# A change to a kernel

A Trainium2 kernel in raw Bass. Each change is traced through the code before it is run; then its result is given, and at the end why.

## The inputs

From the reference program:

~~~python
kernel_name = 'mk_adaln_d1_jaxref_r4_cf851a'
_drawn_inputs = setup_inputs
def setup_inputs(seed: int=0):
    np.random.seed(seed)
    _w = jnp.asarray
    def _L0_attn_setup():
        import jax, jax.numpy as jnp
        import numpy as np
        B, SQ, H = (2, 512, 512)
        NH = 16
        HN = H // NH
        key = jax.random.key(seed)
        ks = jax.random.split(key, 6)
        query = jax.random.normal(ks[0], (B, SQ, H), dtype=jnp.float32)
        k_in = jax.random.normal(ks[1], (B, SQ, H), dtype=jnp.float32)
        v_in = jax.random.normal(ks[2], (B, SQ, H), dtype=jnp.float32)
        Wqkv = jax.random.normal(ks[3], (3 * H, H), dtype=jnp.float32) * (1.0 / np.sqrt(H))
        Wproj = jax.random.normal(ks[4], (H, H), dtype=jnp.float32) * (1.0 / np.sqrt(H))
        bproj = jnp.zeros((H,), dtype=jnp.float32)
        return {'query': query, 'key': k_in, 'value': v_in, 'Wqkv': Wqkv, 'Wproj': Wproj, 'bproj': bproj}
    _L0_attn_in = _L0_attn_setup()
    def _L0_ffn_setup():
        import jax, jax.numpy as jnp
        import numpy as np
        B, S, D, H = (4, 512, 512, 2048)
        def fwht(x):
            orig_shape = x.shape
            n = orig_shape[-1]
            x = x.reshape(-1, n)
            h = 1
            while h < n:
                xb = x.reshape(-1, n // (2 * h), 2, h)
                a = xb[:, :, 0, :]
                b = xb[:, :, 1, :]
                x = jnp.stack([a + b, a - b], axis=2).reshape(-1, n)
                h *= 2
            scale = jnp.asarray(1.0 / np.sqrt(n), dtype=x.dtype)
            return (x * scale).reshape(orig_shape)
        key = jax.random.key(seed)
        kx, k1, k2, k3 = jax.random.split(key, 4)
        x = jax.random.normal(kx, (B, S, D), dtype=jnp.float32)
        W1 = jax.random.normal(k1, (H, D), dtype=jnp.float32) * (1.0 / np.sqrt(D))
        W2 = jax.random.normal(k2, (D, H), dtype=jnp.float32) * (1.0 / np.sqrt(H))
        W3 = jax.random.normal(k3, (H, D), dtype=jnp.float32) * (1.0 / np.sqrt(D))
        return {'x': x, 'W1': W1, 'W2': W2, 'W3': W3}
    _L0_ffn_in = _L0_ffn_setup()
    _L0_c = _w((lambda *s: np.random.randn(*s).astype(np.float32) * 0.05)(2, 512))
    _L0_wmod = _w((lambda *s: np.random.randn(*s).astype(np.float32) * 0.05)(512, 6 * 512) * 512 ** (-0.5))
    _d = {'L0_attn_query': _L0_attn_in['query'], 'L0_attn_key': _L0_attn_in['key'], 'L0_attn_value': _L0_attn_in['value'], 'L0_attn_Wqkv': _L0_attn_in['Wqkv'], 'L0_attn_Wproj': _L0_attn_in['Wproj'], 'L0_attn_bproj': _L0_attn_in['bproj'], 'L0_ffn_W1': _L0_ffn_in['W1'], 'L0_ffn_W2': _L0_ffn_in['W2'], 'L0_ffn_W3': _L0_ffn_in['W3'], 'L0_c': _L0_c, 'L0_wmod': _L0_wmod}
    _x0 = _d['L0_attn_query']
    _d['L0_attn_query'] = jax.random.normal(jax.random.fold_in(jax.random.key(seed), 1), (2, 2048, 512), dtype=_x0.dtype)
    del _x0
    return _d
def setup_inputs(seed=0):
    import zlib
    import numpy as np
    out = dict(_drawn_inputs(seed))
    spreads = {'L0_attn_bproj': (0.0, 1.191)}
    factors = {'L0_attn_Wqkv': 3.951, 'L0_attn_Wproj': 3.93}
    for name, (base, spread) in spreads.items():
        noise = np.random.default_rng([zlib.crc32(name.encode()), seed]).standard_normal(out[name].shape)
        drawn = base * np.exp(spread * noise) if base else spread * noise
        out[name] = jnp.asarray(drawn.astype(out[name].dtype))
    for name, factor in factors.items():
        out[name] = (out[name] * factor).astype(out[name].dtype)
    return out
~~~

## The kernel

This version passes the check below. Parts that the changes do not touch are left out, as marked.

~~~python
from contextlib import ExitStack
import concourse.bass as bass
from concourse import mybir
ALU = mybir.AluOpType
ACT = mybir.ActivationFunctionType
X = mybir.AxisListType.X
F32 = mybir.dt.float32
F32R = mybir.dt.float32r
P = 128
B, S, D = 2, 2048, 512
NH, HD = 16, 32
HID = 2048
DC = D // P
HC = HID // P
TK = 4
TOK = TK * P
ST = S // TOK
TILES = B * ST
HEADS = B * NH
KT = S // P
QJ = S // TOK
EPS = 1e-5
HI, LO = 0, 1
# ... lines 24 to 29 left out
    last = None
# ... lines 31 to 38 left out
def prepare(nc, ins, keep, scratch):
    ident, wqk, wv, wp, shift, scale1 = (keep[k] for k in ("ident", "wqk", "wv", "wp", "shift", "scale1"))
    NAT, FULL, OB, BANKS, PIECES, STAGES = 4, 4, 4, 6, 4, 4
# ... lines 42 to 49 left out
    def act_reads(n):
        kind, _, c = jobs[n]
        return {"w2": 1 - c % 2, "rows": 2, "turn": len(SHIFTS), "had": 1 - c % 2}[kind]
    def dve_reads(n):
        kind, _, c = jobs[n]
# ... lines 55 to 59 left out
    with ExitStack() as ctx:
        def sb(name, shape, dt=F32):
            return ctx.enter_context(nc.sbuf_tensor(name, shape, dt))
        def sem(name):
            return ctx.enter_context(nc.semaphore(name))
# ... lines 65 to 80 left out
        ps = ctx.enter_context(nc.psum_tensor("ps_prep", [P, BANKS, D], F32))
# ... lines 82 to 110 left out
        with nc.Block() as block:
            @block.sync
            def _(sp):
# ... lines 114 to 117 left out
                def load_rows(m):
# ... lines 119 to 123 left out
                    else:
                        src = ins["wqkv"].rearrange("(j h t d) n -> j t h d n", h=TK, t=3, d=HD)
# ... lines 126 to 136 left out
                sp.dma_start(bpb[:, :], ins["bproj"].partition_broadcast(2 * HD)).then_inc(const_in, 16)
# ... lines 138 to 196 left out
            def _(act):
                for n in range(0, HC, 2):
                    act.wait_ge(job_pe, n + 1)
                    act.activation(w2a[:, n, :], ps[:, n % BANKS, :], ACT.Copy).then_inc(job_act, 1)
# ... lines 201 to 203 left out
                for r, n in enumerate(row_jobs):
                    src = ps[:, n % BANKS, :]
                    act.wait_ge(job_pe, n + 1)
                    act.activation(target(n)[HI], by_chunk(src), ACT.Copy).then_inc(job_act, 1)
                    if r >= FULL:
                        act.wait_ge(row_low, r - FULL + 1)
                    act.activation(full[:, r % FULL, :], src, ACT.Copy).then_inc(job_act, 1)
                act.wait_ge(mod_mm, DC)
                act.activation(mod[:, :], pmod[:, 0, :], ACT.Copy).then_inc(mod_read, 1)
                act.activation(graw[:, :], pmod[0:2 * HD, 1, :], ACT.Copy).then_inc(mod_read, 1)
                act.wait_ge(job_pe, turn_job + 1)
                for g, x in enumerate(SHIFTS):
                    src = by_chunk(ps[:, turn_job % BANKS, :])[:, :, g * HD:g * HD + B]
                    scale = x in (CA, CB)
                    dst = (scale1 if scale else shift)[:, x, :].rearrange("p (c b) -> p c b", b=B)
                    if scale:
                        act.activation(dst, src, ACT.Identity, bias=one[:, 0:1]).then_inc(job_act, 1)
                    else:
                        act.activation(dst, src, ACT.Copy).then_inc(job_act, 1)
# ... lines 223 to 228 left out
            def _(dve):
# ... lines 230 to 234 left out
                def butterfly(m):
                    stage, minus = m // 2, m % 2
                    h = 1 << stage
                    src, dst = (w2a[:, :, :].rearrange("p c n -> p (c n)"), w2b[:, :])
                    if stage % 2:
                        src, dst = dst, src
                    src = src.rearrange("p (n t w) -> p t n w", t=2, w=h * D)
                    dst = dst.rearrange("p (n t w) -> p t n w", t=2, w=h * D)
                    if m:
                        dve.wait_ge(fly, m)
                    dve.tensor_tensor(dst[:, minus], src[:, 0], src[:, 1],
                                      ALU.subtract if minus else ALU.add).then_inc(fly, 1)
# ... lines 247 to 263 left out
                dve.tensor_tensor(gbias[:, :], gain[:, :], bpb[:, :], ALU.mult).then_inc(gains_done, 1)
                for j in range(1, HC, 2):
                    transformed(dve, j)
                    dve.tensor_scalar(ob[:, j % OB, :], ps[:, (first_had + j) % BANKS, :], HID ** -0.5, None,
                                      ALU.mult).then_inc(job_dve, 1)
# ... lines 269 to 292 left out
def norm_stats(dve, chain, rooted, t, x, st, mv, dev, rstd, nmr):
    base = LINKS * t
    for k in range(TK):
        last = dve.bn_stats(st[:, k, :], x[:, k, :])
# ... lines 297 to 300 left out
        last = dve.bn_aggr(mv[:, k, :], st[:, k, :])
    last.then_inc(chain, 1)
    dve.wait_ge(chain, base + 2)
    dve.tensor_scalar(dev, mv[:, :, 1], EPS, None, ALU.add).then_inc(chain, 1)
# ... lines 305 to 308 left out
def project_qkv(nc, ins, keep, scratch):
    ident, wqk, wv, shift, scale1 = (keep[k] for k in ("ident", "wqk", "wv", "shift", "scale1"))
# ... lines 311 to 315 left out
    BANKS = 4
    OB = 4
    with ExitStack() as ctx:
        def sb(name, shape, dt=F32):
            return ctx.enter_context(nc.sbuf_tensor(name, shape, dt))
        def sem(name):
            return ctx.enter_context(nc.semaphore(name))
# ... lines 323 to 328 left out
        ps = ctx.enter_context(nc.psum_tensor("ps_qkv", [P, BANKS, TOK], F32))
        pt = ctx.enter_context(nc.psum_tensor("ps_ht", [P, DC, TOK], F32))
# ... lines 331 to 340 left out
        with nc.Block() as block:
            @block.sync
            def _(sp):
# ... lines 344 to 346 left out
                def store(s, b):
                    for j in range(NQK):
                        sp.wait_ge(out_lo, NJ * (2 * s + b) + j + 1)
                        dst = scratch["q" if j < 4 else "k"]
                        r0 = b * NH * HD + (j % 4) * P
                        sp.dma_start(dst[:, r0:r0 + P, bass.ds(s * TOK, TOK)].rearrange("l r n -> r l n"),
                                     raw(ob[:, j % OB, :, :])).then_inc(ob_out[j % OB], 16)
                    sp.wait_ge(out_hi, NJ * (2 * s + b + 1))
                    sp.dma_start(scratch["v"][b * NH:(b + 1) * NH, :, bass.ds(s * TK * HD, TK * HD)].rearrange(
# ... lines 356 to 368 left out
            def _(pe):
                def turn(s, b, fresh=False):
# ... lines 371 to 375 left out
                    for c in range(DC):
                        for k in range(TK):
                            last = pe.transpose(pt[:, c, k * P:(k + 1) * P], xn[:, b, k, c * P:(c + 1) * P],
                                                ident[:, :])
# ... lines 380 to 397 left out
                def tile(s, b, nxt, fresh=False):
                    for j in range(NJ):
                        results(s, b, j, fresh)
                        if j == MID and nxt:
                            turn(*nxt)
                turn(0, 0, True)
# ... lines 404 to 411 left out
            def _(act):
# ... lines 413 to 423 left out
                def high_parts(s, b, fresh=False):
# ... lines 425 to 427 left out
                    for c in range(DC):
                        act.wait_ge(turned, DC * t + c + 1)
                        act.activation(ht[:, b, HI, c, :], pt[:, c, :], ACT.Identity,
                                       bias=shift[:, SA, B * c + b:B * c + b + 1],
                                       scale=scale1[:, CA, B * c + b:B * c + b + 1]).then_inc(h_hi, 1)
                def tile(s, b, nxt, fresh=False):
                    if nxt:
                        normalise(*nxt, fresh and b == 0)
                    for j in range(NJ):
                        n = NJ * (2 * s + b) + j
                        act.wait_ge(mm, n + 1)
                        if j < NQK:
                            if not (fresh and b == 0 and j < OB):
                                act.wait_ge(ob_out[j % OB], 16 * (2 * (2 * s + b) + j // OB))
                            act.activation(ob[:, j % OB, HI, :], ps[:, j % BANKS, :], ACT.Copy).then_inc(out_hi, 1)
                        else:
                            if j == NQK and not fresh:
                                act.wait_ge(v_out[b], 16 * s)
                            act.activation(vst[:, b, :, j - NQK, :],
                                           ps[:, j % BANKS, :].rearrange("p (h d) -> p h d", h=NH),
                                           ACT.Copy).then_inc(out_hi, 1)
# ... lines 449 to 460 left out
            def _(dve):
# ... lines 462 to 468 left out
                def low_parts(s, b, fresh=False):
                    t = 2 * s + b
                    for c in range(DC):
                        dve.wait_ge(h_hi, DC * t + c + 1)
                        dve.tensor_scalar(full[:, c, :], pt[:, c, :], scale1[:, CA, B * c + b:B * c + b + 1],
                                          shift[:, SA, B * c + b:B * c + b + 1], ALU.mult,
                                          ALU.add).then_inc(h_full, 1)
                    for c in range(DC):
                        dve.wait_ge(h_full, DC * t + c + 1)
                        dve.tensor_tensor(ht[:, b, LO, c, :], full[:, c, :], ht[:, b, HI, c, :],
                                          ALU.subtract).then_inc(h_lo, 1)
                def tile(s, b, nxt, fresh=False):
                    if nxt:
                        measure(*nxt, fresh and b == 0)
                    for j in range(NJ):
                        n = NJ * (2 * s + b) + j
                        dve.wait_ge(out_hi, n + 1)
                        if j < NQK:
                            dve.tensor_tensor(ob[:, j % OB, LO, :], ps[:, j % BANKS, :], ob[:, j % OB, HI, :],
                                              ALU.subtract).then_inc(out_lo, 1)
                        else:
                            dve.wait_ge(out_lo, n)
                            dve.memset(mark[:, :], 0.0).then_inc(out_lo, 1)
                        if j == MID + 1 and nxt:
                            low_parts(*nxt)
                low_parts(0, 0)
                tile(0, 0, (0, 1), True)
                tile(0, 1, (1, 0), True)
                with dve.Fori(1, ST - 1) as s:
                    tile(s, 0, (s, 1))
                    tile(s, 1, (s + 1, 0))
                tile(ST - 1, 0, (ST - 1, 1))
                tile(ST - 1, 1, None)
SLOTS, RING = 4, 8
NM = KT * QJ
# ... lines 504 to 518 stand in the diff
        for i, k in enumerate(g):
            n += i > 0
            if k == kt:
                return n + (i == 0)
    raise ValueError(kt)
def bursts(last):
    own = [[] for _ in range(PAIRS)]
# ... lines 526 to 554 stand in the diff
        def sem(name):
            return ctx.enter_context(nc.semaphore(name))
        qst = sb("qst", [KR + 2, SLOTS, S], F32R)
# ... lines 558 to 564 stand in the diff
        recc = sb("recc", [P, 2, KT])
        mxp = sb("mxp", [P, 2, KT, QJ])
        mx = sb("mx", [P, 2, KT])
        mrow = sb("mrow", [KT, 2, P], F32R)
        ones = sb("ones", [P, HD])
# ... lines 570 to 576 stand in the diff
        scores = sem("b_scores")
        exp_done = sem("b_exp_done")
        mm_max = sem("b_mm_max")
        mx_done = sem("b_mx_done")
        mx_all = sem("b_mx_all")
        mx_turned = sem("b_mx_turned")
        m_split = sem("b_m_split")
# ... lines 584 to 589 stand in the diff
        sum_out = [sem(f"b_sum_out{i}") for i in range(2)]
        out_done = [sem(f"b_out_done{i}") for i in range(2)]
        sums_in = sem("b_sums_in")
        inverted = sem("b_inverted")
        rec_out = [sem(f"b_rec_out{i}") for i in range(2)]
        def heads(eng, step):
            for r in range(SLOTS):
                step(r, 0, r)
            with eng.Fori(1, HEADS // SLOTS - 1) as i:
                for r in range(SLOTS):
                    step(i * SLOTS + r, i, r)
            i = HEADS // SLOTS - 1
            for r in range(SLOTS):
                step(i * SLOTS + r, i, r)
        def exists(g):
# ... lines 605 to 616 stand in the diff
                def load(g, slot):
                    rows = bass.ds(g * HD, HD)
                    q, k = scratch["q"], scratch["k"]
                    for r, part in enumerate((HI, LO, HI)):
                        sp.dma_start(raw(qst[r * HD:(r + 1) * HD, slot, :]), q[part, rows, :]).then_inc(loaded[slot], 16)
                    for r, part in enumerate((HI, HI, LO)):
                        sp.dma_start(raw(kst[r * HD:(r + 1) * HD, slot, :]), k[part, rows, :]).then_inc(loaded[slot], 16)
                    sp.dma_start(v[:, slot, :, :].rearrange("p k d -> p (k d)"),
                                 scratch["v"][bass.ds(g, 1)].rearrange("o p n -> (o p) n")).then_inc(loaded[slot], 16)
                def max_row(g, slot):
                    sp.wait_ge(m_split, 2 * (g + 1))
                    for part in (HI, LO):
                        r = KR + part
                        sp.dma_start(raw(qst[r:r + 1, slot, :]).rearrange("o (t n) -> o t n", t=KT),
                                     raw(mrow[:, part, :])).then_inc(m_row, 16)
                def store_ctx(g, par, pair):
                    sp.wait_ge(ctx_read, g + 1)
                    for j in range(QJ):
                        sp.dma_start(scratch["ctx"][par, bass.ds(pair * HD, HD), j * TOK:(j + 1) * TOK],
                                     ctxo[j * HD:(j + 1) * HD, par, :]).then_inc(out_done[par], 16)
                def store_sum(g, par):
                    sp.wait_ge(sum_read, g + 1)
                    sp.dma_start(scratch["sum"][bass.ds(g, 1), :].rearrange("o (j n) -> (o j) n", j=QJ),
                                 sumo[0:P:HD, par, :]).then_inc(sum_out[par], 16)
                def fetch_sum(g, par, nth):
                    sp.wait_ge(sum_out[par], 16 * nth)
                    sp.dma_start(sumc[:, par, :], scratch["sum"][bass.ds(g, 1), :].rearrange(
                        "o (p n) -> (o p) n", p=P)).then_inc(sums_in, 16)
                def store_rec(g, par):
                    sp.wait_ge(inverted, g + 1)
                    sp.dma_start(scratch["rec"][bass.ds(g, 1), :].rearrange("o (p n) -> (o p) n", p=P),
                                 recc[:, par, :]).then_inc(rec_out[par], 16)
                def step(g, i, r):
                    par = (r - 1) % 2
                    if exists(g - 1):
                        if exists(g + 3):
# ... lines 653 to 672 stand in the diff
                sp.wait_ge(rec_out[0], 16 * HEADS // 2)
                sp.wait_ge(rec_out[1], 16 * (HEADS // 2 - 1))
            @block.tensor
            def _(pe):
                def maximum(h, slot, u, bank):
                    qt, kc = u // QJ, u % QJ
                    pe.matmul(pmax[:, bank, :], qst[0:KR, slot, qt * P:(qt + 1) * P],
# ... lines 680 to 705 stand in the diff
                    kt, j = n // QJ, n % QJ
                    if n == 0:
                        pe.wait_ge(m_row, 32 * (g + 1))
                    if n >= ER:
                        pe.wait_ge(exp_done, NM * g + n - ER + 1)
                    elif exists(g - 1):
                        pe.wait_ge(exp_done, NM * g + (0 if r == 0 else n - ER + 1))
                    pe.matmul(pexp[:, score_bank(r, n), :], kst[:, r, kt * P:(kt + 1) * P],
                              qst[:, r, j * TOK:(j + 1) * TOK], start=True, stop=True).then_inc(scores, 1)
                def weigh(g, slot, kt):
                    pe.wait_ge(exp_done, NM * g + QJ * (kt + 1))
                    if kt == 0 and exists(g - 1):
                        pe.wait_ge(ctx_read, g)
                    for j in range(QJ):
# ... lines 720 to 745 stand in the diff
                        pe.wait_ge(loaded[(r + 1) % SLOTS], LOADS * (i + 1 + (r + 1) // SLOTS))
                    for b in range(PAIRS):
                        if b == PAIRS - EARLY // 8 and exists(g + 2):
                            pe.wait_ge(loaded[(r + 2) % SLOTS], LOADS * (i + 1 + (r + 2) // SLOTS))
                        m = q = 8 * b
                        for x in ORDER:
                            if x == "M":
                                ahead(g, r, m)
                                m += 1
                            else:
# ... lines 756 to 762 stand in the diff
                    if u >= MR:
                        pe.wait_ge(mx_done, u - MR + 1)
                    maximum(0, 0, u, u % MR)
                for n in range(NM):
                    if n == NM - EARLY:
                        pe.wait_ge(loaded[1], LOADS)
                    ahead(-1, -1, n)
# ... lines 770 to 776 stand in the diff
                    kt, j = n // QJ, n % QJ
                    if j == 0:
# ... lines 779 to 786 stand in the diff
                    act.activation(prob[:, kt % RING, j * TOK:(j + 1) * TOK], pexp[:, score_bank(r, n), :],
                                   ACT.Exp, scale=SCALE).then_inc(exp_done, 1)
                def read_ctx(g, i, r):
                    par = r % 2
                    if exists(g - 2):
                        act.wait_ge(out_done[par], OUTS * (2 * i + r // 2))
                    act.wait_ge(pv_done, KT * (g + 1))
                    act.activation(ctxo[:, par, :], pctx[:, :], ACT.Copy).then_inc(ctx_read, 1)
                def read_sum(g, i, r):
                    par = r % 2
# ... lines 797 to 806 stand in the diff
                            exp(g, r, n)
                        if exists(g - 1):
# ... lines 809 to 815 stand in the diff
                read_sum(LAST, HEADS // SLOTS - 1, SLOTS - 1)
            @block.vector
            def _(dve):
                dve.memset(ones[:, :], 1.0).then_inc(ones_set, 1)
                def reduce(count, u, par, bank):
                    dve.wait_ge(mm_max, count)
                    dve.tensor_reduce(mxp[:, par, u // QJ, u % QJ:u % QJ + 1], pmax[:, bank, :], X,
                                      ALU.max).then_inc(mx_done, 1)
                def rows_max(h, par):
                    dve.wait_ge(mx_done, NM * (h + 1))
                    dve.tensor_reduce(mx[:, par, :], mxp[:, par, :, :], X, ALU.max).then_inc(mx_all, 1)
                def split_max(h):
# ... lines 828 to 836 stand in the diff
                    dve.wait_ge(sums_in, 16 * (g + 1))
                    if exists(g - 2):
                        dve.wait_ge(rec_out[par], 16 * (2 * i + r // 2))
# ... lines 840 to 853 stand in the diff
                            split_max(g + 1)
                for u in range(EARLY):
# ... lines 856 to 878 stand in the diff
    with ExitStack() as ctx:
        def sb(name, shape, dt=F32):
            return ctx.enter_context(nc.sbuf_tensor(name, shape, dt))
        def sem(name):
            return ctx.enter_context(nc.semaphore(name))
        gains = sb("gains", [P, 2, B, D])
        cin = sb("cin", [P, 2, DC, TOK])
        rb = sb("rb", [P, 2, DC, TOK])
        cs = sb("cs", [P, 2, 2, DC, TOK], F32R)
        xin = sb("xin2", [P, 2, TK, D])
        x2 = sb("x2", [P, 2, TK, D])
        xn = sb("xn2", [P, 2, TK, D])
        h2 = sb("h2", [P, 2, DC, TOK])
        st = sb("st2", [P, TK, 6])
        mv = sb("mv2", [P, TK, 2])
        dev = sb("dev2", [P, TK])
        rstd = sb("rstd2", [P, 2, TK])
        nmr = sb("nmr2", [P, 2, TK])
        sums = sb("sums2", [P, KT])
        recs = sb("recs2", [P, KT])
        po = ctx.enter_context(nc.psum_tensor("po", [P, TK, D], F32))
        pt = ctx.enter_context(nc.psum_tensor("pt2", [P, DC, TOK], F32))
# ... lines 901 to 924 left out
        with nc.Block() as block:
            @block.sync
            def _(sp):
                def load_ctx(t):
# ... lines 929 to 931 left out
                    sp.dma_start(cin[:, t % 2, :, :], scratch["ctx"][b].rearrange("(c p) n -> p c n", p=P)[
                        :, :, s * TOK:(s + 1) * TOK]).then_inc(ctx_in[t % 2], 16)
                def load_rec(t):
# ... lines 935 to 939 left out
                    for c in range(DC):
                        for i in range(TK):
                            g = B * (c * TK + i) + b
                            sp.dma_start(rb[i * HD:(i + 1) * HD, t % 2, c, :],
                                         scratch["rec"][g, s * TOK:(s + 1) * TOK].partition_broadcast(HD)
# ... lines 945 to 961 left out
                sp.dma_start(sums[:, :], scratch["sum"][HEADS - 1, :].rearrange("(p n) -> p n", p=P)).then_inc(sums_in, 16)
# ... lines 963 to 969 left out
                sp.dma_start(scratch["rec"][HEADS - 1, :].rearrange("(p n) -> p n", p=P), recs[:, :]).then_inc(rec_out, 16)
# ... lines 971 to 985 left out
            def _(pe):
# ... lines 987 to 994 left out
                def turn(t):
# ... lines 996 to 998 left out
                    for c in range(DC):
                        for k in range(TK):
                            last = pe.transpose(pt[:, c, k * P:(k + 1) * P], xn[:, t % 2, k, c * P:(c + 1) * P], ident[:, :])
# ... lines 1002 to 1004 left out
                for t in range(2, TILES):
                    project(t)
                    turn(t - 2)
                turn(TILES - 2)
                turn(TILES - 1)
            @block.gpsimd
            def _(pool):
                def scale_ctx(t):
                    pool.wait_ge(ctx_in[t % 2], 16 * (t // 2 + 1))
                    pool.wait_ge(rec_in[t % 2], 4 * RECS * (t // 2 + 1))
                    for c in range(DC):
                        pool.tensor_tensor(cin[:, t % 2, c, :], cin[:, t % 2, c, :], rb[:, t % 2, c, :],
                                           ALU.mult).then_inc(c_scaled, 1)
                def bias(t):
                    pool.wait_ge(x_in[t % 2], 16 * (t // 2 + 1))
                    for k in range(TK):
                        pool.tensor_tensor(xin[:, t % 2, k, :], xin[:, t % 2, k, :], gains[:, 1, t // ST, :],
                                           ALU.add).then_inc(x_bias, 1)
# ... lines 1023 to 1030 left out
            def _(act):
                def ctx_high(t):
                    if t >= 2:
                        act.wait_ge(mm, TK * (t - 1))
                    for c in range(DC):
                        act.wait_ge(c_scaled, DC * t + c + 1)
                        act.activation(cs[:, t % 2, HI, c, :], cin[:, t % 2, c, :], ACT.Copy).then_inc(c_hi, 1)
# ... lines 1038 to 1065 left out
            def _(dve):
# ... lines 1067 to 1071 left out
                def residual(t):
# ... lines 1073 to 1075 left out
                    for k in range(TK):
                        dve.wait_ge(mm, TK * t + k + 1)
                        dve.tensor_tensor(x2[:, t % 2, k, :], po[:, k, :], gains[:, 0, t // ST, :],
                                          ALU.mult).then_inc(scaled, 1)
                    for k in range(TK):
                        dve.wait_ge(scaled, TK * t + k + 1)
                        dve.wait_ge(x_bias, TK * t + k + 1)
                        dve.tensor_tensor(x2[:, t % 2, k, :], x2[:, t % 2, k, :], xin[:, t % 2, k, :],
                                          ALU.add).then_inc(resid, 1)
# ... lines 1085 to 1096 left out
def feed_forward(nc, ins, keep, scratch, out):
    ident = keep["ident"]
    SPLIT_AT = 11
    W2R = 4
    with ExitStack() as ctx:
        def sb(name, shape, dt=F32):
            return ctx.enter_context(nc.sbuf_tensor(name, shape, dt))
        def sem(name):
            return ctx.enter_context(nc.semaphore(name))
# ... lines 1106 to 1140 left out
        with nc.Block() as block:
            @block.sync
            def _(sp):
# ... lines 1144 to 1149 left out
                def load_w2(n, h, fresh=False):
                    if not fresh:
                        sp.wait_ge(down, n - W2R + 1)
                    sp.dma_start(raw(w2[:, h % W2R, LO, :]), scratch["w2"][h]).then_inc(w2_in[h % W2R], 16)
# ... lines 1154 to 1203 left out
            def _(pe):
                def up(t, s, b, h, fresh=False):
# ... lines 1206 to 1365 left out
def program(nc, x, wqkv, wproj, bproj, w1, w2, w3, c, wmod, identity, hadamard, out):
    ins = dict(x=x, wqkv=wqkv, wproj=wproj, bproj=bproj, w1=w1, w2=w2, w3=w3, c=c, wmod=wmod,
               identity=identity, hadamard=hadamard)
    def dram(name, shape, dt=F32):
        return nc.dram_tensor(name, shape, dt, kind="Internal").ap()
# ... lines 1371 to 1382 left out
    with ExitStack() as whole:
        keep = {}
        def sb(stack, name, shape, dt=F32):
            keep[name] = stack.enter_context(nc.sbuf_tensor(name, shape, dt))
        sb(whole, "ident", [P, P])
        with ExitStack() as most:
# ... lines 1389 to 1391 left out
            with ExitStack() as early:
# ... lines 1393 to 1400 left out
                keep["x_in"] = [early.enter_context(nc.semaphore(f"a_x_in{i}")) for i in range(2)]
                for name in ("chain", "rooted", "stats"):
                    keep[name] = early.enter_context(nc.semaphore("a_" + name))
# ... lines 1404 to 1410 left out
def kernel(**inputs):
# ... lines 1412 to 1421 left out
    for name, a in given:
        a = _np.ascontiguousarray(a)
        arrays[f"in_{name}_dram"] = a
        args.append(nc.dram_tensor(f"in_{name}_dram", a.shape, _mybir.dt.from_np(a.dtype), kind="ExternalInput").ap())
# ... lines 1426 to 1429 left out
~~~

## The check

Each version is built for the chip and then run in the instruction-level simulator with its race detector on. The run must end, and the outputs must be finite and agree with the reference within bounds. A version can fail by a data race, a semaphore race, a deadlock, NaN or inf, wrong values, a read of memory that it has not written, or a refusal by the build. The simulator fills memory that was never written with NaN and refuses most reads of bytes that still belong to an earlier tile. The race detector takes semaphore waits and drains, with what follows from them, as order. Queue order serves between TensorE's matmuls and transposes, except in the row-tile case below; on another engine it does not order a compute instruction's write after an earlier compute instruction's read, whatever the distance. It also counts as data races, when nothing orders them, two engines on one PSUM bank and 32-partition quadrant, reads included; two matmuls from different row tiles of one tiling mode into one bank and quadrant; and two Pool instructions in which different Q7 cores both read or both write the same 16 partitions, the cores being counted from each operand's start partition. A wait on an engine's compute instruction covers its earlier compute instructions. Most reads of SBUF or PSUM bytes last written under another tensor's name are refused, padding included.

## Change 1, to the kernel above

~~~diff
--- before.py
+++ after.py
@@ -504,15 +504,19 @@
 PAIRS = KT // 2
 EARLY = 16
 ORDER = "MqMqMqMqMqMqqMqM"
-POOLED = ((0, 1, 2, 3), (5, 6, 7, 8), (10, 11, 12, 13, 14))
-BARE = (4, 9, 15)
-UNITS = (4, "a", 9, "b", 15, "c")
-UNITS_LAST = (4, "a", 9, "b", 10, 11, 12, 13, 14, 15)
-GROUP = {"a": 0, "b": 1, "c": 2}
+POOLED = ((0, 1, 2, 3), (5, 6, 7, 8), (11, 12, 13, 15))
+CARRIED = (4, 9, 10, 14)
+MERGES = 6
 ADDS = sum(len(g) - 1 for g in POOLED)
-TURN_AFTER = 48
-TURN_BANK = 1
+TURN_AFTER, UNIT_AFTER = 48, 55
 INVERT_AT = 44
+RING_ORDER = []
+for _n in range(NM):
+    RING_ORDER.append(_n)
+    if _n == TURN_AFTER:
+        RING_ORDER.append("turn")
+    if _n == UNIT_AFTER:
+        RING_ORDER.append("unit")
 def adds_until(kt):
     n = 0
     for g in POOLED:
@@ -526,29 +530,22 @@
     late = [[] for _ in range(PAIRS)]
     for kt in range(KT):
         b = kt // 2 + 1
-        (own[b] if b < PAIRS else late[b - PAIRS]).append(("weigh", kt))
-    if last:
-        for kt in (4, 9, 10, 11, 12, 13):
-            own[kt // 2 + 1].append(("unit", kt))
-        own[4].append(("unit", "a"))
-        own[6].insert(2, ("unit", "b"))
-        late[0] += [("unit", 14), ("unit", 15)]
-    else:
-        own[3].append(("unit", 4))
-        own[4].append(("unit", "a"))
-        own[5].append(("unit", 9))
-        own[6].append(("unit", "b"))
-        late[0].append(("unit", 15))
-        late[2].append(("unit", "c"))
+        to = own[b] if b < PAIRS else late[b - PAIRS]
+        to.append(("weigh", kt))
+        if last:
+            to.append(("add up", kt))
+    if not last:
+        late[UNIT_AFTER // 8].append(("unit", 0))
     return own, late
 def attend(nc, keep, scratch):
     ident = keep["ident"]
     KR = 3 * HD
-    MR, ER = 3, 3
+    MR, ER = 4, 3
     SCALE = HD ** -0.5
     LOADS = 16 * 7
     OUTS = 16 * QJ
     LAST = HEADS - 1
+    LAST_BANK = (RING_ORDER.index("unit") + 1) % MR
     with ExitStack() as ctx:
         def sb(name, shape, dt=F32):
             return ctx.enter_context(nc.sbuf_tensor(name, shape, dt))
@@ -558,7 +555,7 @@
         kst = sb("kst", [KR + 2, SLOTS, S], F32R)
         v = sb("v", [P, SLOTS, KT, HD])
         prob = sb("prob", [P, RING, S])
-        gsum = sb("gsum", [P, len(POOLED), S])
+        gsum = sb("gsum", [P, 5, S])
         ctxo = sb("ctxo", [P, 2, TOK])
         sumo = sb("sumo", [P, 2, TOK])
         sumc = sb("sumc", [P, 2, KT])
@@ -570,7 +567,6 @@
         pexp = ctx.enter_context(nc.psum_tensor("pexp", [P, ER, TOK], F32))
         pmax = ctx.enter_context(nc.psum_tensor("pmax", [P, MR, TOK], F32))
         pctx = ctx.enter_context(nc.psum_tensor("pctx", [P, TOK], F32))
-        psums = ctx.enter_context(nc.psum_tensor("psums", [P, TOK], F32))
         ones_set = sem("b_ones_set")
         stack_ones = sem("b_stack_ones")
         loaded = [sem(f"b_loaded{i}") for i in range(SLOTS)]
@@ -584,6 +580,8 @@
         m_row = sem("b_m_row")
         pv_done = sem("b_pv_done")
         unit_done = sem("b_unit_done")
+        last_added = sem("b_last_added")
+        merged = [sem(f"b_merged{i}") for i in range(MERGES)]
         add_done = sem("b_add_done")
         ctx_read = sem("b_ctx_read")
         sum_read = sem("b_sum_read")
@@ -605,12 +603,16 @@
             return not isinstance(g, int) or 0 <= g < HEADS
         def is_last(g):
             return isinstance(g, int) and g == LAST
-        def unit_index(g, what):
-            return (UNITS_LAST if is_last(g) else UNITS).index(what)
         def score_bank(r, n):
             return (n + r * (NM % ER)) % ER
-        def max_bank(n):
-            return (n + (n > TURN_AFTER)) % MR
+        def ring_bank(what):
+            return RING_ORDER.index(what) % MR
+        def first_sum(r):
+            return gsum[:, r % 2, :]
+        def second_sum(r):
+            return gsum[:, 2 + r % 2, :]
+        def third_sum():
+            return gsum[:, 4, :]
         with nc.Block() as block:
             @block.sync
             def _(sp):
@@ -653,20 +655,24 @@
                             sp.wait_ge(pv_done, KT * g)
                             load(g + 3, (r + 3) % SLOTS)
                         store_ctx(g - 1, par, i * 2 + (r - 1) // 2)
-                        store_sum(g - 1, par)
-                        fetch_sum(g - 1, par, i * 2 + (r - 1) // 2 + 1)
                     else:
                         load(g + 3, (r + 3) % SLOTS)
+                    if exists(g - 2):
+                        fetch_sum(g - 2, r % 2, i * 2 + (r - 2) // 2 + 1)
                     if exists(g + 1):
                         max_row(g + 1, (r + 1) % SLOTS)
+                    if exists(g - 2):
+                        store_rec(g - 2, r % 2)
                     if exists(g - 1):
-                        store_rec(g - 1, par)
+                        store_sum(g - 1, par)
                 for g in range(3):
                     load(g, g)
                 max_row(0, 0)
                 heads(sp, step)
+                fetch_sum(LAST - 1, (LAST - 1) % 2, HEADS // 2)
                 store_ctx(LAST, LAST % 2, HEADS // 2 - 1)
                 store_sum(LAST, LAST % 2)
+                store_rec(LAST - 1, (LAST - 1) % 2)
                 for par in range(2):
                     sp.wait_ge(out_done[par], OUTS * HEADS // 2)
                     sp.wait_ge(sum_out[par], 16 * HEADS // 2)
@@ -680,26 +686,31 @@
                               kst[0:KR, slot, kc * TOK:(kc + 1) * TOK], start=True, stop=True).then_inc(mm_max, 1)
                 def turn_max(h, par):
                     pe.wait_ge(mx_all, h + 1)
-                    pe.transpose(pmax[0:KT, TURN_BANK, 0:P], mx[:, par, :], ident[:, :]).then_inc(mx_turned, 1)
-                def max_free(g, n):
+                    pe.transpose(pmax[0:KT, ring_bank("turn"), 0:P], mx[:, par, :], ident[:, :]).then_inc(mx_turned, 1)
+                def ring_free(g, what):
                     first = NM * g + NM + EARLY
-                    if n == 0 and isinstance(g, int) and g < 0:
-                        pe.wait_ge(mx_done, first)
-                    elif n in (0, 1, TURN_AFTER + 2):
-                        pe.wait_ge(mx_done, first + n - 1)
-                    elif n == TURN_AFTER + MR:
-                        pe.wait_ge(m_split, 2 * (g + 2))
+                    at = RING_ORDER.index(what)
+                    if at >= MR:
+                        before = RING_ORDER[at - MR]
+                        if before == "turn":
+                            pe.wait_ge(m_split, 2 * (g + 2))
+                        elif before == "unit":
+                            if exists(g - 1):
+                                pe.wait_ge(sum_read, g)
+                        else:
+                            pe.wait_ge(mx_done, first + before + 1)
                     else:
-                        pe.wait_ge(mx_done, first + n - 2)
+                        last = max(p for p in range(len(RING_ORDER)) if p % MR == at)
+                        pe.wait_ge(mx_done, first - NM + RING_ORDER[last] + 1)
                 def ahead(g, r, n):
                     u = EARLY + n
                     if u < NM:
                         if exists(g + 1):
-                            max_free(g, n)
-                            maximum(g + 1, (r + 1) % SLOTS, u, max_bank(n))
+                            ring_free(g, n)
+                            maximum(g + 1, (r + 1) % SLOTS, u, ring_bank(n))
                     elif exists(g + 2):
-                        max_free(g, n)
-                        maximum(g + 2, (r + 2) % SLOTS, u - NM, max_bank(n))
+                        ring_free(g, n)
+                        maximum(g + 2, (r + 2) % SLOTS, u - NM, ring_bank(n))
                     if n == TURN_AFTER and exists(g + 1):
                         turn_max(g + 1, (r + 1) % 2)
                 def score(g, r, n):
@@ -720,26 +731,31 @@
                         last = pe.matmul(pctx[j * HD:(j + 1) * HD, :], v[:, slot, kt, :],
                                          prob[:, kt % RING, j * TOK:(j + 1) * TOK], start=(kt == 0), stop=(kt == KT - 1))
                     last.then_inc(pv_done, 1)
-                def unit(g, what):
-                    n, count = unit_index(g, what), len(UNITS_LAST if is_last(g) else UNITS)
-                    if n == 0 and exists(g - 1):
-                        pe.wait_ge(sum_read, g)
-                    if what in GROUP:
-                        k = GROUP[what]
-                        pe.wait_ge(add_done, ADDS * g + adds_until(POOLED[k][-1]))
-                        src = gsum[:, k, :]
+                def unit(g, r):
+                    if exists(g + 3):
+                        ring_free(g + 1, "unit")
                     else:
-                        src = prob[:, what % RING, :]
+                        pe.wait_ge(mx_done, NM * HEADS)
+                    pe.wait_ge(merged[5], 16 * (g + 1))
                     for j in range(QJ):
-                        last = pe.matmul(psums[j * HD:(j + 1) * HD, :], ones[:, :], src[:, j * TOK:(j + 1) * TOK],
-                                         start=(n == 0), stop=(n == count - 1))
+                        last = pe.matmul(pmax[j * HD:(j + 1) * HD, ring_bank("unit"), :], ones[:, :],
+                                         first_sum(r)[:, j * TOK:(j + 1) * TOK], start=True, stop=True)
                     last.then_inc(unit_done, 1)
-                def burst(g, slot, things):
-                    for kind, what in sorted(things, key=lambda x: x[1] == "c", reverse=True):
+                def add_up(kt):
+                    if kt == 0:
+                        pe.wait_ge(mx_done, NM * HEADS)
+                    for j in range(QJ):
+                        last = pe.matmul(pmax[j * HD:(j + 1) * HD, LAST_BANK, :], ones[:, :],
+                                         prob[:, kt % RING, j * TOK:(j + 1) * TOK], start=(kt == 0), stop=(kt == KT - 1))
+                    last.then_inc(last_added, 1)
+                def burst(g, r, things):
+                    for kind, what in things:
                         if kind == "weigh":
-                            weigh(g, slot, what)
+                            weigh(g, r % SLOTS, what)
+                        elif kind == "unit":
+                            unit(g, r)
                         else:
-                            unit(g, what)
+                            add_up(what)
                 def step(g, i, r):
                     own, late = bursts(is_last(g))[0], bursts(False)[1]
                     if exists(g + 1):
@@ -756,7 +772,7 @@
                                 score(g, r, q)
                                 q += 1
                         if late[b] and exists(g - 1):
-                            burst(g - 1, (r - 1) % SLOTS, late[b])
+                            burst(g - 1, r - 1, late[b])
                         burst(g, r, own[b])
                 pe.wait_ge(loaded[0], LOADS)
                 for u in range(EARLY):
@@ -770,7 +786,7 @@
                 pe.wait_ge(ones_set, 1)
                 pe.wait_ge(stack_ones, 1)
                 heads(pe, step)
-                burst(LAST, LAST % SLOTS, bursts(True)[1][0])
+                burst(LAST, SLOTS - 1, bursts(True)[1][0])
             @block.scalar
             def _(act):
                 def exp(g, r, n):
@@ -779,8 +795,10 @@
                         back, old = (0, kt - RING) if kt >= RING else (1, kt + RING)
                         if exists(g - back):
                             act.wait_ge(pv_done, KT * g + kt - RING + 1)
-                            if old in BARE or (is_last(g) and not back and old not in POOLED[0] + POOLED[1]):
-                                act.wait_ge(unit_done, len(UNITS) * g - len(UNITS) * back + unit_index(g - back, old) + 1)
+                            if is_last(g) and not back:
+                                act.wait_ge(last_added, old + 1)
+                            elif old in CARRIED:
+                                act.wait_ge(merged[CARRIED.index(old)], 16 * (g - back + 1))
                             else:
                                 act.wait_ge(add_done, ADDS * g - ADDS * back + adds_until(old))
                     act.wait_ge(scores, NM * g + n + 1)
@@ -797,10 +815,11 @@
                     if exists(g - 2):
                         act.wait_ge(sum_out[par], 16 * (2 * i + r // 2))
                     if is_last(g):
-                        act.wait_ge(unit_done, len(UNITS) * g + len(UNITS_LAST))
+                        act.wait_ge(last_added, KT)
+                        act.activation(sumo[:, par, :], pmax[:, LAST_BANK, :], ACT.Copy).then_inc(sum_read, 1)
                     else:
-                        act.wait_ge(unit_done, len(UNITS) * (g + 1))
-                    act.activation(sumo[:, par, :], psums[:, :], ACT.Copy).then_inc(sum_read, 1)
+                        act.wait_ge(unit_done, g + 1)
+                        act.activation(sumo[:, par, :], pmax[:, ring_bank("unit"), :], ACT.Copy).then_inc(sum_read, 1)
                 def step(g, i, r):
                     for b in range(PAIRS):
                         for n in range(8 * b, 8 * b + 8):
@@ -809,7 +828,7 @@
                             back = (i, r - 1) if r else (i - 1, SLOTS - 1)
                             if b == 0:
                                 read_ctx(g - 1, *back)
-                            if b == 2:
+                            if b == UNIT_AFTER // 8:
                                 read_sum(g - 1, *back)
                 heads(act, step)
                 read_ctx(LAST, HEADS // SLOTS - 1, SLOTS - 1)
@@ -828,9 +847,9 @@
                     dve.wait_ge(mx_turned, h + 1)
                     if exists(h - 1):
                         dve.wait_ge(m_row, 32 * h)
-                    dve.tensor_scalar(mrow[:, HI, :], pmax[0:KT, TURN_BANK, 0:P], -1.0, None, ALU.mult).then_inc(m_split, 1)
+                    dve.tensor_scalar(mrow[:, HI, :], pmax[0:KT, ring_bank("turn"), 0:P], -1.0, None, ALU.mult).then_inc(m_split, 1)
                     dve.wait_ge(m_split, 2 * h + 1)
-                    dve.scalar_tensor_tensor(out=mrow[:, LO, :], in0=pmax[0:KT, TURN_BANK, 0:P], scalar=-1.0,
+                    dve.scalar_tensor_tensor(out=mrow[:, LO, :], in0=pmax[0:KT, ring_bank("turn"), 0:P], scalar=-1.0,
                                              in1=mrow[:, HI, :], op0=ALU.mult, op1=ALU.subtract).then_inc(m_split, 1)
                 def invert(g, i, r):
                     par = r % 2
@@ -840,14 +859,14 @@
                     dve.reciprocal(recc[:, par, :], sumc[:, par, :]).then_inc(inverted, 1)
                 def step(g, i, r):
                     for n in range(NM):
-                        if n == INVERT_AT and exists(g - 1):
-                            invert(g - 1, *((i, r - 1) if r else (i - 1, SLOTS - 1)))
+                        if n == INVERT_AT and exists(g - 2):
+                            invert(g - 2, *((i, r - 2) if r >= 2 else (i - 1, r + 2)))
                         u = EARLY + n
                         if u < NM:
                             if exists(g + 1):
-                                reduce(NM * g + NM + u + 1, u, (r + 1) % 2, max_bank(n))
+                                reduce(NM * g + NM + u + 1, u, (r + 1) % 2, ring_bank(n))
                         elif exists(g + 2):
-                            reduce(NM * g + NM + u + 1, u - NM, r % 2, max_bank(n))
+                            reduce(NM * g + NM + u + 1, u - NM, r % 2, ring_bank(n))
                         if u == NM - 1 and exists(g + 1):
                             rows_max(g + 1, (r + 1) % 2)
                         if n == TURN_AFTER and exists(g + 1):
@@ -856,23 +875,63 @@
                     reduce(u + 1, u, 0, u % MR)
                 step(-1, 0, -1)
                 heads(dve, step)
+                invert(LAST - 1, HEADS // SLOTS - 1, SLOTS - 2)
             @block.gpsimd
             def _(pool):
+                def exp_ready(g, kt):
+                    pool.wait_ge(exp_done, NM * g + QJ * (kt + 1))
+                def add(g, dst, k, m):
+                    kt = POOLED[k][m]
+                    exp_ready(g, kt)
+                    if m > 1:
+                        pool.wait_ge(add_done, ADDS * g + adds_until(kt) - 1)
+                    a = prob[:, POOLED[k][0] % RING, :] if m == 1 else dst
+                    pool.tensor_tensor(dst, a, prob[:, kt % RING, :], ALU.add).then_inc(add_done, 1)
+                def carry(g, dst, kt):
+                    exp_ready(g, kt)
+                    pool.dma_start(dst, prob[:, kt % RING, :], accum_op=ALU.add).then_inc(merged[CARRIED.index(kt)], 16)
+                def merge(dst, src, i):
+                    pool.dma_start(dst, src, accum_op=ALU.add).then_inc(merged[i], 16)
+                def join_second(g):
+                    pool.wait_ge(merged[3], 16 * (g + 1))
+                    pool.wait_ge(merged[1], 16 * (g + 1))
+                    merge(first_sum(g), second_sum(g), 4)
+                def join_third(g):
+                    pool.wait_ge(merged[4], 16 * (g + 1))
+                    pool.wait_ge(add_done, ADDS * (g + 1))
+                    merge(first_sum(g), third_sum(), 5)
                 def head(g):
-                    n = 0
-                    for k, grp in enumerate(POOLED[:2] if is_last(g) else POOLED):
-                        dst = gsum[:, k, :]
-                        if exists(g - 1):
-                            pool.wait_ge(unit_done, len(UNITS) * g - len(UNITS) + UNITS.index("abc"[k]) + 1)
-                        for m, kt in enumerate(grp[1:]):
-                            pool.wait_ge(exp_done, NM * g + QJ * (kt + 1))
-                            a = prob[:, grp[0] % RING, :] if m == 0 else dst
-                            if m:
-                                pool.wait_ge(add_done, ADDS * g + n)
-                            pool.tensor_tensor(dst, a, prob[:, kt % RING, :], ALU.add).then_inc(add_done, 1)
-                            n += 1
+                    if g >= 2:
+                        pool.wait_ge(unit_done, g - 1)
+                    add(g, first_sum(g), 0, 1)
+                    if g:
+                        join_second(g - 1)
+                    add(g, first_sum(g), 0, 2)
+                    add(g, first_sum(g), 0, 3)
+                    if g:
+                        join_third(g - 1)
+                    pool.wait_ge(add_done, ADDS * g + adds_until(POOLED[0][-1]))
+                    carry(g, first_sum(g), 4)
+                    if g >= 2:
+                        pool.wait_ge(merged[4], 16 * (g - 1))
+                    for m in (1, 2, 3):
+                        add(g, second_sum(g), 1, m)
+                    pool.wait_ge(add_done, ADDS * g + adds_until(POOLED[1][-1]))
+                    carry(g, second_sum(g), 9)
+                    pool.wait_ge(merged[0], 16 * (g + 1))
+                    carry(g, first_sum(g), 10)
+                    if g:
+                        pool.wait_ge(merged[5], 16 * g)
+                    add(g, third_sum(), 2, 1)
+                    add(g, third_sum(), 2, 2)
+                    pool.wait_ge(merged[2], 16 * (g + 1))
+                    carry(g, first_sum(g), 14)
+                    add(g, third_sum(), 2, 3)
                 pool.memset(kst[KR:KR + 2, :, :].bitcast(F32), 1.0).then_inc(stack_ones, 1)
-                heads(pool, lambda g, i, r: head(g))
+                for g in range(LAST):
+                    head(g)
+                join_second(LAST - 1)
+                join_third(LAST - 1)
 def project_out(nc, ins, keep, scratch):
     ident, wp, shift, scale1 = (keep[k] for k in ("ident", "wp", "shift", "scale1"))
     RECS = 16 * DC
~~~

### Trace

1. Hunks in order.
- Constants: `POOLED`, `CARRIED = (4, 9, 10, 14)`, and `RING_ORDER`, which is n = 0..63 with "turn" after 48 and "unit" after 55.
- `bursts`: one late `("unit", 0)` at index 6; the last head uses `("add up", kt)`.
- `MR` 3 to 4, `LAST_BANK`; `gsum` 3 to 5 slots; `psums` removed.
- New semaphores `last_added` and `merged[0..5]`; new bank and slot helpers.
- SP: sum fetch and reciprocal store move to g - 2.
- PE: `ring_free`, `unit` into `pmax`, `add_up`.
- ACT: exp waits and `read_sum` from `pmax`.
- DVE: `ring_bank`, `invert` delayed one head.
- Pool: adds plus accumulating DMAs, unrolled over 31 heads.

2. Space. PSUM is `pexp` 3 + `pmax` 4 + `pctx` 1 = 8 banks, which fits. `gsum` grows by 2 * 8 KiB = 16 KiB. The large SBUF tensors are prob 64, qst 32, kst 32, gsum 40, v 8, ctxo 4 and sumo 4: 184 KiB. The kept tensors' declarations are left out, so the total cannot be formed. Nothing printed exceeds the space.

3. Legality of the DMAs. `pool.dma_start(dst, prob[...], accum_op=ALU.add)` is an fp32 SBUF-to-SBUF accumulate on the Pool queue. The Trainium skill ties accumulating DMAs to that queue and says nothing holds the destination between their read and write, so overlaps need waits. Both sides are [128, 2048].

4. Are the accumulates on `first_sum(g)` ordered?
- Carry 4 follows `add_done` 9g + 3; carry 10 waits `merged[0]` 16(g+1); carry 14 waits `merged[2]`.
- `join_second` waits `merged[3]` and `merged[1]`; `join_third` waits `merged[4]` and 9(g+1) adds.
- `unit` waits `merged[5]`.
- Reuse at g waits `unit_done` g - 1, the unit of g - 2. Second-slot reuse waits `merged[4]` 16(g-1). Third-slot reuse waits `merged[5]` 16g.

Each semaphore's earlier increment is also waited before its next DMA. The chain is closed by these lines.

5. Can exp overwrite a prob slot still being read? For kt = 2 at head g, old = 10 is carried: the wait is `merged[2]` 16g. For kt = 3, old = 11: `adds_until(11)` = 7. For kt = 7, old = 15: 9. In the last head with kt ≥ 8, `last_added` old + 1 serves. All reads of the ring have a wait, with `pv_done` for weigh.

6. Do the delayed SP and DVE steps stall? In step g SP fetches g - 2, whose sum it stored at the end of step g - 1. DVE inverts g - 2 at n = 44. `max_row(g+1)` needs the split at n = 48, then `store_rec(g-2)` and `store_sum(g-1)` follow. At r = 0 the `nth` value is 2i + (-2)//2 + 1 = 2i, the even heads through 4i - 2. Pool's `unit_done` g - 1 at head g comes from step g - 1, burst 6, whose `merged[5]` comes from Pool head g - 1 after its group-0 adds. No cycle appears.

7. The max ring. Positions: n = 48 at 48, "turn" at 49, n = 49..55 at 50..56, "unit" at 57, n = 56..63 at 58..65. Both "turn" and "unit" give bank 1 (49 % 4, 57 % 4). Between them position 53 is n = 52, also bank 1. In a middle step G the order is turn, DVE split, n = 52 after `m_split` 2(G+2), reduce, then unit after `mx_done` first + 53. The unit is safe there because n = 52 waits for the split and precedes it on PE.

8. The wrap: position 0 takes bank 0 after position 64, n = 62, so the wait is first - NM + 63. Position 1 follows position 65, n = 63, also correctly. Position 61, n = 59, waits `sum_read` G - 1, covering `read_sum` of the head before the one just summed. But the unit at position 57 in step G writes head G - 1's sum, so is `sum_read` g one short of the required G? In that call g is G, and `sum_read` G means heads 0..G-1 have been read, which covers head G - 1. That suspicion closes.

9. The ring's end: what happens at G = 30? `ahead(30, 2, 48)` has u = 64 and `exists(32)` is false, so no maximum is issued for n = 48..63. `n == TURN_AFTER and exists(31)` is still true, so `turn_max(31, 1)` transposes into bank 1. DVE, at n = 48, runs `split_max(31)`: two reads of `pmax[0:KT, 1, 0:P]`, after `mx_turned` 32. After b = 6, PE runs `burst(29, 1, late[6])`, that is `unit(29, 1)`, writing all four quadrants of bank 1.

10. Which wait orders that write after the split's reads? `exists(g + 3)` is `exists(32)`, false, so the branch is `pe.wait_ge(mx_done, NM * HEADS)`, 2048. The reduction that makes 2048 is step 30's u = 63, n = 47, issued on DVE before `rows_max(31)` and `split_max(31)`. Reaching 2048 therefore says nothing about the later split. The n = 52 matmul that would have waited `m_split` is absent.

11. Could another wait imply it? The unit also waits `merged[5]` 16 * 30, whose chain is Pool adds, exp and earlier DMAs for heads 29 and 30. The score waits between the turn and the unit use `exp_done`. ACT's waits are on scores, PV, sums, merges and stored outputs. The split's `m_split` reaches SP in `max_row(31)`; the resulting `m_row` 32 * 32 is waited by PE only at step 31, n = 0. SP's later items in step 30 are `store_rec(28)` and `store_sum(29)`, and the latter needs the very unit in question. The `loaded` wait at b = 6 needs `exists(32)`, so it is skipped. No path leads from either split instruction to this PE write.

12. Remaining end cases. `unit(30)` at step 31 comes after `m_row` 1024, so the split is covered. The sum read of head 29 precedes exps that PE has waited on. `add_up` uses bank 2 after `mx_done` 2048. These hold.

13. The forecast is an unordered pair at step 30: DVE reads pmax bank 1, partitions 0..15, while PE's sum matmul writes the same bank and quadrant. The Trainium skill treats two engines on one bank and quadrant as a collision needing a semaphore. The missing order is present on every schedule, even if the split usually finishes first in time. No earlier fault was found, so a data race should be reported.

Verdict before the run: it fails with a data race (chance of passing: 6 in 100).

### Result

The version failed with a data race.

~~~text
PsumBankConflict: PSUM bank conflict (core 0): PE WRITE(pmax) and the earlier DVE READ(pmax) both use PSUM bank 4, partitions 0-31, and nothing orders them: the earlier instruction is DVE instruction #2461 and engine PE is only synchronized with DVE instructions through #2459.
Prior Instruction I-13662 : DVE TensorScalarPtr wait:S[b_m_split]>=63 out=[dt.float32r@mrow_set+128:[[256, 16], [1, 128]]] in=[dt.float32@pmax_set+512:[[2048, 16], [1, 128]], -1, dt.float32r@mrow_set:[[256, 16], [1, 128]]] op0=AluOpType.mult reverse0=False op1=AluOpType.subtract reverse1=False apply_transpose=False is_tensor_scalar_addr=False is_scalar_tensor_tensor=True is_tensor_tensor_scan=False negate_second_output=False  update:S[b_m_split]++1
Current Instruction I-8361 :  PE Matmult wait:S[b_merged5]>=480 out=[dt.float32@pmax_set+512:[[2048, 32], [1, 512]]] in=[dt.float32@gsum_set+2048:[[10240, 128], [1, 512]], dt.float32@ones_set:[[32, 128], [1, 32]]] start_tensor_calc=True stop_tensor_calc=True tile_size=(128, 32) tile_position=(0, 0) 
~~~

## Trying a fix

Steps 9 to 11 of the trace found this: instruction #2461 is the second DVE read of `split_max(31)`, and the `PE` write waiting for `b_merged5` at 480 = 16 * 30 is `unit(29, 1)`. A repair can make that write wait for `m_split` at 2 * HEADS = 64.

~~~diff
--- before.py
+++ after.py
@@ -737,4 +737,5 @@
                     else:
                         pe.wait_ge(mx_done, NM * HEADS)
+                        pe.wait_ge(m_split, 2 * HEADS)
                     pe.wait_ge(merged[5], 16 * (g + 1))
                     for j in range(QJ):
~~~

The count 64 needs both split instructions of head 31, so the unit of head 29 follows both reads of bank 1. The new risk is a deadlock, but the split needs only the turn already issued by PE and `m_row` 992, sent by SP in step 29; neither depends on this unit. For head 30 the count is already reached. The Pool merges and the delayed sum steps have run only up to this point, so a later hidden fault remains possible. Chance of passing: 88 in 100.

The patched version passed the check.

The run bears out the cause and the patch: it cures the fault, and the passing check shows neither a deadlock nor a fault hidden behind the first; the patched version was not run on a chip. The forecast's "the split needs only the turn already issued by PE and `m_row` 992" is too narrow. DVE first runs `invert(28)` at n = 44, which waits `sums_in` 16 * 29 = 464, supplied by SP in step 30 without this unit. The patch gives up the freedom of `unit(29, 1)` to start before the split ends. The kept 2048 wait is implied by the new one. `add_up` writes bank 2 and needs no such wait.

## Why change 1 failed

The rule is the checker's: two engines on one PSUM bank and 32-partition quadrant need order, and a count reached by an earlier instruction of an engine says nothing about its later ones.

Before the change the sums went to `psums`, a bank of their own, so no sum matmul could meet the split. The pmax bank of the turn was reused only by later maxima, whose first one waited `m_split`.

The Trainium skill's PSUM page says the hardware does not arbitrate such accesses, so overlap on a chip would raise an error, and a colliding read mostly returns wrong data. Whether the timing overlaps was not run.

The trace in hindsight. Steps 9 to 11 decided it: the missing n = 52 matmul, the 2048 reached before the split, and no other path from the split to PE.

Step 8 is false where it says "Position 61, n = 59, waits `sum_read` G - 1, covering `read_sum` of the head before the one just summed". In step G the call is `ring_free(G, 59)` and waits `sum_read` G, covering head G - 1, the one just summed. The step's own later sentence gives G.

Step 2 left the SBUF total open because of left-out declarations; the program reached simulation, so the build found room. Step 12's end cases held, and the patched version passed with no second fault.

To carry over. When a ring's reuse wait sits on one user and that user is skipped in the last trips, check that the next writer of the bank is ordered after the last reader, by a wait on it or on something that follows from it; a wait that only an earlier instruction of that engine satisfies is not enough.
